# A change to a kernel

A Trainium2 kernel in Tile for eight cores. Each change is traced through the code before it is run; then its result is given, and at the end why.

## The inputs

From the reference program:

~~~python
kernel_name = 'mk_flamingo_gated_d1_seqx_r4_d19e44'
~~~

The reference program's inputs, by name, type and shape, before any split over the cores:

~~~text
x: bfloat16 [4, 512, 256]
ctx_768: bfloat16 [4, 1024, 192]
g_xattn: bfloat16 [1]
g_ffn: bfloat16 [1]
L0_xattn_Wq: bfloat16 [256, 256]
L0_xattn_bq: bfloat16 [256]
L0_xattn_Wk: bfloat16 [192, 256]
L0_xattn_bk: bfloat16 [256]
L0_xattn_Wv: bfloat16 [192, 256]
L0_xattn_bv: bfloat16 [256]
L0_xattn_Wo: bfloat16 [256, 256]
L0_xattn_bo: bfloat16 [256]
L0_ffn_norm_weight: bfloat16 [256]
L0_ffn_router_w: bfloat16 [8, 256]
L0_ffn_sw1: bfloat16 [256, 1024]
L0_ffn_sb1: bfloat16 [1024]
L0_ffn_sw2: bfloat16 [1024, 256]
L0_ffn_sb2: bfloat16 [256]
L0_ffn_ew1: bfloat16 [8, 256, 1024]
L0_ffn_eb1: bfloat16 [8, 1024]
L0_ffn_ew2: bfloat16 [8, 1024, 256]
L0_ffn_eb2: bfloat16 [8, 256]
~~~

## The kernel

This version passes the check below.

~~~python
import contextlib
import concourse.bass as bass
import concourse.tile as tile
from concourse import mybir
from concourse.masks import make_identity
BF = mybir.dt.bfloat16
F32 = mybir.dt.float32
I32 = mybir.dt.int32
U32 = mybir.dt.uint32
ACT = mybir.ActivationFunctionType
ALU = mybir.AluOpType
X = mybir.AxisListType.X
SCORE_LIMIT = 64.0
WHY = "the values are counts of at most 256 selected slots"
def input_shard_spec():
    return {
        "x": (("core_a", "core_b"), "hbm", None),
        "ctx_768": (("core_a", "core_b"), None, None),
    }
def kernel(tc, ins, outs):
    nc = tc.nc
    P = 128
    PE, AC, DV, PL = (mybir.EngineType.PE, mybir.EngineType.Activation, mybir.EngineType.DVE,
                      mybir.EngineType.Pool)
    V, A, G, T = nc.vector, nc.scalar, nc.gpsimd, nc.tensor
    with (
        tc.sbuf_pool(name="const", bufs=1) as cp,
        tc.sbuf_pool(name="wts", bufs=1) as wp,
        tc.sbuf_pool(name="work", bufs=1) as sb,
        tc.sbuf_pool(name="pp", bufs=6) as pp,
        tc.sbuf_pool(name="rot", bufs=3) as rot,
        tc.sbuf_pool(name="sl", bufs=1) as sl,
        tc.psum_pool(name="ps_s", bufs=2) as ps_s,
        tc.psum_pool(name="ps_o", bufs=1) as ps_o,
        tc.psum_pool(name="ps_h", bufs=2) as ps_h,
        tc.psum_pool(name="ps_m", bufs=1) as ps_m,
        tc.block(schedule_with_timeline_sim=True),
    ):
        x_sb = sb.tile([P, 2, 256], BF, name="x_sb")
        nc.sync.dma_start(out=x_sb[:], in_=ins["x"][0].rearrange("(t p) d -> p t d", p=P))
        ctx_sb = sb.tile([P, 8, 192], BF, name="ctx_sb")
        for n in range(2):
            nc.sync.dma_start(out=ctx_sb[:, 4 * n:4 * n + 4, :],
                              in_=ins["ctx_768"][0].rearrange("(p j) d -> p j d", j=8)[:, 4 * n:4 * n + 4, :])
        wk = cp.tile([96, 2, 256], BF, name="wk")
        nc.sync.dma_start(out=wk[:], in_=ins["L0_xattn_Wk"][:].rearrange("(k p) n -> p k n", p=96))
        brow0 = cp.tile([4, P], BF, name="brow0")
        nc.sync.dma_start(out=brow0[0:2, :], in_=ins["L0_xattn_bq"][:].rearrange("(r c) -> r c", c=P))
        nc.sync.dma_start(out=brow0[2:4, :], in_=ins["L0_xattn_bk"][:].rearrange("(r c) -> r c", c=P))
        wq = cp.tile([P, 2, 256], BF, name="wq")
        nc.sync.dma_start(out=wq[:], in_=ins["L0_xattn_Wq"][:].rearrange("(k p) n -> p k n", p=P))
        wv = cp.tile([96, 2, 256], BF, name="wv")
        nc.sync.dma_start(out=wv[:], in_=ins["L0_xattn_Wv"][:].rearrange("(k p) n -> p k n", p=96))
        gb = cp.tile([P, 2], BF, name="gb")
        nc.sync.dma_start(out=gb[:, 0:1], in_=ins["g_xattn"][:].partition_broadcast(P))
        nc.sync.dma_start(out=gb[:, 1:2], in_=ins["g_ffn"][:].partition_broadcast(P))
        brow = cp.tile([P, P], BF, name="brow")
        NB_SB1, NB_EB2, NB_BO, NB_BV, NB_SB2, NB_NW = 64, 72, 88, 90, 92, 94
        wo = cp.tile([P, 2, 280], BF, name="wo")
        rw8 = cp.tile([8, 256], BF, name="rw8")
        eb8 = cp.tile([8, 256], BF, name="eb8")
        nc.sync.dma_start(out=brow[NB_BO:NB_BO + 2, :], in_=ins["L0_xattn_bo"][:].rearrange("(r c) -> r c", c=P))
        nc.sync.dma_start(out=brow[NB_BV:NB_BV + 2, :], in_=ins["L0_xattn_bv"][:].rearrange("(r c) -> r c", c=P))
        nc.sync.dma_start(out=brow[NB_SB2:NB_SB2 + 2, :], in_=ins["L0_ffn_sb2"][:].rearrange("(r c) -> r c", c=P))
        nc.sync.dma_start(out=brow[NB_NW:NB_NW + 2, :],
                          in_=ins["L0_ffn_norm_weight"][:].rearrange("(r c) -> r c", c=P))
        nc.sync.dma_start(out=brow[0:64, :], in_=ins["L0_ffn_eb1"][:].rearrange("e (r c) -> (e r) c", c=P))
        nc.sync.dma_start(out=brow[64:72, :], in_=ins["L0_ffn_sb1"][:].rearrange("(r c) -> r c", c=P))
        nc.sync.dma_start(out=brow[72:88, :], in_=ins["L0_ffn_eb2"][:].rearrange("e (r c) -> (e r) c", c=P))
        nc.sync.dma_start(out=rw8[:], in_=ins["L0_ffn_router_w"][:, :])
        nc.sync.dma_start(out=eb8[:], in_=ins["L0_ffn_eb2"][:, :])
        nc.sync.dma_start(out=wo[:, :, 0:256], in_=ins["L0_xattn_Wo"][:].rearrange("(k p) n -> p k n", p=P))
        w1 = [wp.tile([P, 2, 1024], BF, name=f"w1_{e}") for e in range(9)]
        w2 = [wp.tile([P, 8, 256], BF, name=f"w2_{e}") for e in range(9)]
        nc.sync.dma_start(out=w1[8][:], in_=ins["L0_ffn_sw1"][:].rearrange("(k p) n -> p k n", p=P))
        nc.sync.dma_start(out=w2[8][:], in_=ins["L0_ffn_sw2"][:].rearrange("(k p) n -> p k n", p=P))
        for e in range(8):
            nc.sync.dma_start(out=w1[e][:], in_=ins["L0_ffn_ew1"][e].rearrange("(k p) n -> p k n", p=P))
            nc.sync.dma_start(out=w2[e][:], in_=ins["L0_ffn_ew2"][e].rearrange("(k p) n -> p k n", p=P))
        man0 = tc.manual_schedule(engines={PE, DV, PL})
        man0.__enter__()
        warm = sb.tile([P, 1], F32, name="warm")
        wz = cp.tile([P, 256], BF, name="wz")
        V.memset(wz[:], 0.0)
        V.memset(warm[:], 0.0)
        A.activation(warm[:], warm[:], ACT.Exp)
        V.memset(brow[96:P, :], 0.0)
        zl = cp.tile([P, 280], BF, name="zl")
        V.memset(zl[:], 0.0)
        mhalf = cp.tile([P, 1], F32, name="mhalf")
        G.memset(mhalf[:], -0.5)
        ident = cp.tile([P, P], BF, name="ident")
        make_identity(nc, ident[:])
        hm = cp.tile([P, 8], F32, name="hm")
        G.memset(hm[:], 1.0)
        G.affine_select(out=hm[:], in_=hm[:], compare_op=ALU.is_ge, fill=0.0, base=0,
                        pattern=[[-16, 8]], channel_multiplier=1)
        G.affine_select(out=hm[:], in_=hm[:], compare_op=ALU.is_ge, fill=0.0, base=15,
                        pattern=[[16, 8]], channel_multiplier=-1)
        iota8 = cp.tile([P, 8], F32, name="iota8")
        G.iota(iota8[:], pattern=[[1, 8]], base=0, channel_multiplier=0, allow_small_or_imprecise_dtypes=True)
        va = sb.tile([P, 8, 16, 17], BF, name="va")
        G.memset(va[:, :, :, 16:17], 1.0)
        wu_ps = ps_s.tile([P, 1024], F32, tag="S", name="wu_ps")
        for i in range(12):
            T.matmul(wu_ps[:, 0:256], lhsT=wz[:, 0:P], rhs=wz[:], start=True, stop=True)
        st = sb.tile([P, 2, 6], F32, name="st")
        mv = sb.tile([P, 2, 2], F32, name="mv")
        rstd = sb.tile([P, 2], F32, name="rstd")
        xh = sb.tile([P, 2, 256], BF, name="xh")
        def ln_stats(t):
            V.bn_stats(out=st[:, t, :], in_=x_sb[:, t, :])
            V.bn_aggr(out=mv[:, t, :], in_=st[:, t, :])
            V.tensor_scalar_add(out=rstd[:, t:t + 1], in0=mv[:, t, 1:2], scalar1=1e-5)
            G.tensor_tensor(out=rstd[:, t:t + 1], in0=rstd[:, t:t + 1], in1=mhalf[:], op=ALU.pow)
        def x_hat(t):
            V.tensor_scalar(out=xh[:, t, :], in0=x_sb[:, t, :], scalar1=mv[:, t, 0:1], scalar2=rstd[:, t:t + 1],
                            op0=ALU.subtract, op1=ALU.mult)
        ln_stats(0)
        x_hat(0)
        cT = sb.tile([96, 2, 1024], BF, name="cT")
        def c_tr(n, k):
            c_ps = (ps_h, ps_s)[n].tile([96, 512], BF, tag="hS"[n], name="c_ps")
            for j in range(4):
                T.transpose(c_ps[:, j * P:(j + 1) * P], ctx_sb[:, n * 4 + j, k * 96:(k + 1) * 96], ident[:])
            return c_ps
        def c_out(n, k, c_ps):
            (A.copy, V.tensor_copy)[k](out=cT[:, k, n * 512:(n + 1) * 512], in_=c_ps[:])
        kT = sb.tile([P, 2, 1024], BF, name="kT")
        qT = sb.tile([P, 2, 256], BF, name="qT")
        qz = sb.tile([P, 2, 16, P], BF, name="qz")
        bt = cp.tile([P, 4], F32, name="bt")
        def k_half(m, n, eng):
            k_ps = ps_h.tile([P, 512], F32, tag="h", name="k_ps")
            for k in range(2):
                T.matmul(k_ps[:], lhsT=wk[:, k, m * P:(m + 1) * P], rhs=cT[:, k, n * 512:(n + 1) * 512],
                         start=(k == 0), stop=(k == 1))
            if eng is A:
                A.activation(kT[:, m, n * 512:(n + 1) * 512], k_ps[:], ACT.Identity, bias=bt[:, 2 + m:3 + m])
            else:
                V.tensor_scalar_add(out=kT[:, m, n * 512:(n + 1) * 512], in0=k_ps[:], scalar1=bt[:, 2 + m:3 + m])
        xT = sb.tile([P, 2, 2, P], BF, name="xT")
        def x_tr(t):
            xT_ps = ps_m.tile([P, 2, P], BF, tag="m", name="xT_ps")
            for k in range(2):
                T.transpose(xT_ps[:, k, :], xh[:, t, k * P:(k + 1) * P], ident[:])
            V.tensor_copy(out=xT[:, t, :, :], in_=xT_ps[:])
        def q_proj(t, m):
            q_ps = ps_m.tile([P, P], F32, tag="m", name="q_ps")
            for k in range(2):
                T.matmul(q_ps[:], lhsT=wq[:, k, m * P:(m + 1) * P], rhs=xT[:, t, k, :], start=(k == 0), stop=(k == 1))
            V.tensor_scalar_add(out=qT[:, m, t * P:(t + 1) * P], in0=q_ps[:], scalar1=bt[:, m:m + 1])
        def q_mask(t, h, eng):
            eng.tensor_scalar_mul(out=qz[:, t, h, :], in0=qT[:, h // 8, t * P:(t + 1) * P],
                                  scalar1=hm[:, h % 8:h % 8 + 1])
        c00 = c_tr(0, 0)
        c_out(0, 0, c00)
        c01 = c_tr(0, 1)
        c_out(0, 1, c01)
        c10 = c_tr(1, 0)
        c_out(1, 0, c10)
        x_tr(0)
        c11 = c_tr(1, 1)
        bt_ps = ps_o.tile([P, 4], BF, tag="o", name="bt_ps")
        T.transpose(bt_ps[:], brow0[:], ident[0:4, 0:4])
        c_out(1, 1, c11)
        V.tensor_copy(out=bt[:], in_=bt_ps[:])
        k_half(0, 0, A)
        q_proj(0, 0)
        q_mask(0, 0, V)
        q_mask(0, 1, V)
        k_half(0, 1, A)
        iota_c = cp.tile([P, 256], BF, name="iota_c")
        G.iota(iota_c[:], pattern=[[1, 256]], base=0, channel_multiplier=0, allow_small_or_imprecise_dtypes=True)
        iota_b = cp.tile([P, P], BF, name="iota_b")
        G.iota(iota_b[:], pattern=[[1, P]], base=1, channel_multiplier=0, allow_small_or_imprecise_dtypes=True)
        tri = cp.tile([P, P], BF, name="tri")
        G.memset(tri[:], 1.0)
        G.affine_select(out=tri[:], in_=tri[:], compare_op=ALU.is_ge, fill=0.0, base=-1,
                        pattern=[[1, P]], channel_multiplier=-1)
        ones = cp.tile([P, P], BF, name="ones")
        last_const = G.memset(ones[:], 1.0)
        o_tiles = {}
        first_exp = []
        last_s = [None]
        def scores(t, h):
            m = h // 8
            s_ps = ps_s.tile([P, 8, P], F32, tag="S", name="s_ps")
            for j in range(8):
                last_s[0] = T.matmul(s_ps[:, j, :], lhsT=kT[:, m, j * P:(j + 1) * P], rhs=qz[:, t, h, :], start=True, stop=True)
            p_sb = pp.tile([P, 8, P], BF, tag="p", name="p_sb")
            first_exp.append(A.activation(p_sb[:], s_ps[:], ACT.Exp, scale=0.25))
            return p_sb
        zeroth = [scores(0, 0), scores(0, 1)]
        s_mark = last_s[0]
        ln_stats(1)
        man0.__exit__(None, None, None)
        for h in range(2, 8):
            q_mask(0, h, V)
        first_v = None
        def v_proj(g):
            nonlocal first_v
            with tc.issue_after(s_mark.ins):
                v_ps = ps_h.tile([P, 2, 256], F32, tag="h", name="v_ps")
                for j in range(2):
                    for k in range(2):
                        T.matmul(v_ps[:, j, :], lhsT=cT[:, k, (g * 2 + j) * P:(g * 2 + j + 1) * P], rhs=wv[:, k, :],
                                 start=(k == 0), stop=(k == 1))
            first_v = V.tensor_copy(out=va[:, g * 2:g * 2 + 2, :, 0:16], in_=v_ps[:].rearrange("p j (h d) -> p j h d", d=16))
        def av(t, h, p_sb):
            if h == 0:
                o_tiles[t] = (ps_o, ps_m)[t].tile([P, 280], F32, tag="om"[t], name="o_ps")
                T.matmul(o_tiles[t][:, 0:272], lhsT=zl[:, 0:P], rhs=zl[:, 0:272], start=True, stop=False,
                         skip_group_check=True)
            for j in range(8):
                T.matmul(o_tiles[t][:, h * 17:(h + 1) * 17], lhsT=p_sb[:, j, :], rhs=va[:, j, h, :], start=False,
                         stop=(h == 15 and j == 7), skip_group_check=True)
        at = sb.tile([P, 2, 256], BF, name="at")
        rl = sb.tile([P, 2, 16], F32, name="rl")
        aT = sb.tile([P, 2, 2, P], BF, name="aT")
        def norm_heads(t, half):
            ov = o_tiles[t][:, 0:272].rearrange("p (h d) -> p h d", d=17)[:, half * 8:half * 8 + 8, :]
            V.reciprocal(out=rl[:, t, half * 8:half * 8 + 8], in_=ov[:, :, 16])
            V.tensor_mul(out=at[:, t, half * P:(half + 1) * P].rearrange("p (h d) -> p h d", d=16),
                         in0=ov[:, :, 0:16],
                         in1=rl[:, t, half * 8:half * 8 + 8].unsqueeze(2).to_broadcast([P, 8, 16]))
        def select(t, half):
            V.copy_predicated(out=at[:, t, half * P:(half + 1) * P], mask=slow[:].to_broadcast([P, P]),
                              data=slow_at[:, t, half * P:(half + 1) * P])
        def attention(t, hooks, ps):
            for h in range(16):
                for f in hooks.get(h, ()):
                    f()
                if h + 2 < 16:
                    ps.append(scores(t, h + 2))
                if h >= 1:
                    with tc.issue_after(last_s[0].ins):
                        av(t, h - 1, ps[h - 1])
            av(t, 15, ps[15])
        def rest_q():
            k_half(1, 0, V)
            k_half(1, 1, V)
            q_proj(0, 1)
            for h in range(8, 16):
                q_mask(0, h, V)
            x_hat(1)
            x_tr(1)
            for m in range(2):
                q_proj(1, m)
            for h in range(16):
                q_mask(1, h, G)
        tg = cp.tile([P, 2], F32, name="tg")
        btf = cp.tile([P, 64], F32, name="btf")
        colb = cp.tile([P, 4], BF, name="colb")
        nwb = cp.tile([P, 2, 256], F32, name="nwb")
        rwf = cp.tile([8, 256], F32, name="rwf")
        r3 = cp.tile([8, 3, 256], BF, name="r3")
        rw3 = cp.tile([P, 2, 24], BF, name="rw3")
        woT = cp.tile([P, 2, 256], BF, name="woT")
        wrf = cp.tile([P, 2, 8], F32, name="wrf")
        xb = sb.tile([P, 2, 256], F32, name="xb")
        lb = sb.tile([P, 8], F32, name="lb")
        xrT = sb.tile([P, 2, 256], BF, name="xrT")
        lx = sb.tile([P, 3, 8], F32, name="lx")
        def weight_work():
            with tc.issue_after(first_exp[0].ins):
                A.activation(tg[:], gb[:], ACT.Exp, scale=2.0)
            V.tensor_scalar_add(out=tg[:], in0=tg[:], scalar1=1.0)
            V.reciprocal(out=tg[:], in_=tg[:])
            V.tensor_scalar(out=tg[:], in0=tg[:], scalar1=-2.0, scalar2=1.0, op0=ALU.mult, op1=ALU.add)
            xr_ps = ps_h.tile([P, 2, 2, P], BF, tag="h", name="xr_ps")
            for t in range(2):
                for k in range(2):
                    T.transpose(xr_ps[:, k, t, :], x_sb[:, t, k * P:(k + 1) * P], ident[:])
            V.tensor_copy(out=xrT[:], in_=xr_ps[:].rearrange("p k t c -> p k (t c)"))
            bc_ps = ps_h.tile([P, P], BF, tag="h", name="bc_ps")
            T.transpose(bc_ps[:], brow[:], ident[:])
            V.tensor_copy(out=btf[:], in_=bc_ps[:, 0:64])
            V.tensor_copy(out=colb[:], in_=bc_ps[:, NB_BO:NB_BO + 4])
            nw_ps = ps_h.tile([P, 4, P], F32, tag="h", name="nw_ps")
            for i, r in enumerate((NB_NW, NB_NW + 1, NB_SB2, NB_SB2 + 1)):
                T.matmul(nw_ps[:, i, :], lhsT=ident[:, r:r + 1].to_broadcast([P, P]), rhs=brow[:], start=True, stop=True)
            V.tensor_copy(out=nwb[:], in_=nw_ps[:].rearrange("p (a b) c -> p a (b c)", a=2))
            V.tensor_mul(out=rwf[:], in0=rw8[:], in1=nwb[0:8, 0, :])
            for i in range(3):
                V.tensor_copy(out=r3[:, i, :], in_=rwf[:])
                if i < 2:
                    V.tensor_sub(out=rwf[:], in0=rwf[:], in1=r3[:, i, :])
            r3_ps = ps_h.tile([P, 2, 3, 8], BF, tag="h", name="r3_ps")
            for k in range(2):
                for i in range(3):
                    T.transpose(r3_ps[:, k, i, :], r3[:, i, k * P:(k + 1) * P], ident[0:8, 0:8])
            V.tensor_copy(out=rw3[:], in_=r3_ps[:].rearrange("p k i e -> p k (i e)"))
            lx_ps = ps_h.tile([P, 3, 24], F32, tag="h", name="lx_ps")
            for i in range(3):
                for k in range(2):
                    T.matmul(lx_ps[:, i, :], lhsT=(xrT[:, k, i * P:(i + 1) * P] if i < 2 else ones[:]), rhs=rw3[:, k, :],
                             start=(k == 0), stop=(k == 1))
            V.reduce_sum(out=lx[:], in_=lx_ps[:].rearrange("p a (i e) -> p a e i", i=3), axis=X)
            wT_ps = ps_h.tile([P, 2, 2, P], BF, tag="h", name="wT_ps")
            for o in range(2):
                for k in range(2):
                    T.transpose(wT_ps[:, o, k, :], wo[:, k, o * P:(o + 1) * P], ident[:])
            V.tensor_copy(out=woT[:], in_=wT_ps[:].rearrange("p o k c -> p o (k c)"))
            wr_ps = ps_h.tile([P, 2, 24], F32, tag="h", name="wr_ps")
            for k in range(2):
                for o in range(2):
                    T.matmul(wr_ps[:, k, :], lhsT=woT[:, o, k * P:(k + 1) * P], rhs=rw3[:, o, :], start=(o == 0),
                             stop=(o == 1))
            V.reduce_sum(out=wrf[:], in_=wr_ps[:].rearrange("p k (i e) -> p k e i", i=3), axis=X)
            for i in range(3):
                V.tensor_copy(out=wo[:, :, 256 + 8 * i:264 + 8 * i], in_=wrf[:])
                if i < 2:
                    V.tensor_sub(out=wrf[:], in0=wrf[:], in1=wo[:, :, 256 + 8 * i:264 + 8 * i])
        def weight_late():
            be_ps = ps_h.tile([P, 280], F32, tag="h", name="be_ps")
            for k in range(2):
                T.matmul(be_ps[:], lhsT=colb[:, 2 + k:3 + k].to_broadcast([P, P]), rhs=wo[:, k, :], start=(k == 0), stop=False,
                         skip_group_check=True)
            for k in range(2):
                T.matmul(be_ps[:, 256:280], lhsT=colb[:, k:k + 1].to_broadcast([P, P]), rhs=rw3[:, k, :], start=False, stop=False,
                         skip_group_check=True)
                T.matmul(be_ps[:, k * P:(k + 1) * P], lhsT=ident[:, NB_BO + k:NB_BO + k + 1].to_broadcast([P, P]),
                         rhs=brow[:], start=False, stop=(k == 1), skip_group_check=True)
            for t in range(2):
                V.scalar_tensor_tensor(out=xb[:, t, :], in0=be_ps[:, 0:256], scalar=tg[:, 0:1], in1=x_sb[:, t, :],
                                       op0=ALU.mult, op1=ALU.add)
            V.reduce_sum(out=lb[:], in_=be_ps[:, 256:280].rearrange("p (i e) -> p e i", i=3), axis=X)
            for t in range(2):
                V.scalar_tensor_tensor(out=lx[:, t, :], in0=lb[:], scalar=tg[:, 0:1], in1=lx[:, t, :],
                                       op0=ALU.mult, op1=ALU.add)
        slow = sb.tile([P, 1], I32, name="slow")
        slow_at = sb.tile([P, 2, 256], BF, name="slow_at")
        with tc.issue_after(last_const.ins):
            G.memset(slow_at[:], 0.0)
        slow_v = []
        def guard():
            blk = cp.tile([P, 8, 16], BF, name="blk")
            with tc.issue_after(first_v.ins):
                V.tensor_copy(out=blk[:], in_=hm[:].unsqueeze(2).to_broadcast([P, 8, 16]))
            am = sb.tile([P, 2, 2], F32, name="am")
            V.tensor_reduce(out=am[:, 0, :], in_=kT[:], axis=X, op=ALU.max, apply_absolute_value=True)
            V.tensor_reduce(out=am[:, 1, :], in_=qT[:], axis=X, op=ALU.max, apply_absolute_value=True)
            ab = sb.tile([P, 2], BF, name="ab")
            V.tensor_mul(out=ab[:], in0=am[:, 0, :], in1=am[:, 1, :])
            bd_ps = ps_m.tile([P, 2], F32, tag="m", name="bd_ps")
            T.matmul(bd_ps[:], lhsT=blk[:].rearrange("p a b -> p (a b)"), rhs=ab[:], start=True, stop=True)
            ok = sb.tile([P, 2], BF, name="ok")
            V.tensor_scalar(out=ok[:], in0=bd_ps[:], scalar1=0.25, scalar2=SCORE_LIMIT, op0=ALU.mult, op1=ALU.is_le)
            ok_ps = ps_m.tile([P, 1], F32, tag="m", name="ok_ps")
            for m in range(2):
                T.matmul(ok_ps[:], lhsT=ones[:], rhs=ok[:, m:m + 1], start=(m == 0), stop=(m == 1))
            V.tensor_scalar(out=slow[:], in0=ok_ps[:], scalar1=255.5, scalar2=None, op0=ALU.is_lt)
            _, val = nc.values_load_multi_w_load_instructions(
                slow[0:1, 0:1], min_val=0, max_val=1, skip_runtime_bounds_check_because="the value is a comparison's result")
            slow_v.append(val[0])
        attention(0, {0: [lambda g=g: v_proj(g) for g in range(4)], 2: [rest_q], 3: [weight_work], 8: [guard]}, zeroth)
        x2 = sb.tile([P, 2, 256], F32, name="x2")
        xc = sb.tile([P, 2, 256], F32, name="xc")
        nb = sb.tile([P, 2, 256], BF, name="nb")
        nT = sb.tile([P, 2, 2, P], BF, name="nT")
        mm = sb.tile([P, 2, 2, 8], BF, name="mm")
        gm = sb.tile([P, 2, 2, 8], BF, name="gm")
        ci = sb.tile([P, 2, 2, 8], I32, name="ci")
        pk = sb.tile([P, 2, 8], F32, name="pk")
        pos = sb.tile([P, 2, 2], F32, name="pos")
        w12 = sb.tile([P, 2, 2], F32, name="w12")
        def sm(shape, dt, name, t):
            return sb.tile(shape, dt, name=f"{name}{t}")
        nb_op = {}
        def post(t, pool, tag, mpool, mtag):
            if t == 0:
                a_ps = pool.tile([P, P], BF, tag=tag, name="a_ps")
                T.transpose(a_ps[:], at[:, t, P:256], ident[:])
                V.tensor_copy(out=aT[:, t, 1, :], in_=a_ps[:])
            else:
                norm_heads(1, 1)
                select(1, 1)
                a_ps = pool.tile([P, 2, P], BF, tag=tag, name="a_ps")
                for k in range(2):
                    T.transpose(a_ps[:, k, :], at[:, t, k * P:(k + 1) * P], ident[:])
                V.tensor_copy(out=aT[:, t, :, :], in_=a_ps[:])
            yield
            y_ps = mpool.tile([P, 280], F32, tag=mtag, name="y_ps")
            for k in range(2):
                T.matmul(y_ps[:], lhsT=aT[:, t, k, :], rhs=wo[:, k, :], start=(k == 0), stop=(k == 1))
            V.scalar_tensor_tensor(out=x2[:, t, :], in0=y_ps[:, 0:256], scalar=tg[:, 0:1], in1=xb[:, t, :],
                                   op0=ALU.mult, op1=ALU.add)
            st2 = sm([P, 6], F32, "st2", t)
            mv2 = sm([P, 2], F32, "mv2", t)
            lg = sm([P, 8], F32, "lg", t)
            V.bn_stats(out=st2[:], in_=x2[:, t, :])
            V.reduce_sum(out=lg[:], in_=y_ps[:, 256:280].rearrange("p (i e) -> p e i", i=3), axis=X)
            V.bn_aggr(out=mv2[:], in_=st2[:])
            V.scalar_tensor_tensor(out=lg[:], in0=lg[:], scalar=tg[:, 0:1], in1=lx[:, t, :], op0=ALU.mult, op1=ALU.add)
            V.scalar_tensor_tensor(out=lg[:], in0=lx[:, 2, :], scalar=mv2[:, 0:1], in1=lg[:], op0=ALU.mult,
                                   op1=ALU.subtract, reverse1=True)
            u2 = sm([P, 1], F32, "u2", t)
            r2 = sm([P, 1], F32, "r2", t)
            V.tensor_scalar(out=u2[:], in0=mv2[:, 1:2], scalar1=1e-5, scalar2=1e-8, op0=ALU.add, op1=ALU.mult)
            mx = sm([P, 8], F32, "mx", t)
            ix = sm([P, 8], U32, "ix", t)
            V.max(out=mx[:], in_=lg[:])
            V.tensor_add(out=u2[:], in0=u2[:], in1=mv2[:, 1:2])
            G.tensor_tensor(out=r2[:], in0=u2[:], in1=mhalf[:], op=ALU.pow)
            V.max_index(out=ix[:], in_max=mx[:], in_values=lg[:])
            i8 = iota8[:].unsqueeze(1).to_broadcast([P, 2, 8])
            ib = ix[:, 0:2].unsqueeze(2).to_broadcast([P, 2, 8])
            V.tensor_tensor(out=mm[:, t, :, :], in0=i8, in1=ib, op=ALU.is_equal)
            V.tensor_tensor(out=gm[:, t, :, :], in0=i8, in1=ib, op=ALU.is_gt)
            mk = sm([P, 8], F32, "mk", t)
            mko = V.tensor_add(out=mk[:], in0=mm[:, t, 0, :], in1=mm[:, t, 1, :])
            with tc.issue_after(mko.ins):
                V.scalar_tensor_tensor(out=xc[:, t, :], in0=x2[:, t, :], scalar=mv2[:, 0:1], in1=nwb[:, 0, :],
                                       op0=ALU.subtract, op1=ALU.mult)
            yield
            r_ps = pool.tile([P, 3, 8], F32, tag=tag, name="r_ps")
            for i, (l, r) in enumerate(((ones, mm), (tri, mm), (ones, gm))):
                for k in range(2):
                    T.matmul(r_ps[:, i, :], lhsT=l[:], rhs=r[:, t, k, :], start=(k == 0), stop=(k == 1))
            V.tensor_scalar_max(out=ci[0:1, t, 0, :], in0=r_ps[0:1, 0, :], scalar1=1.0)
            V.scalar_tensor_tensor(out=pk[:, t, :], in0=r_ps[:, 1, :], scalar=1.0, in1=mk[:], op0=ALU.add, op1=ALU.mult)
            V.tensor_copy(out=ci[0:1, t, 1, :], in_=r_ps[0:1, 2, :])
            rk = sm([P, 3, 8], F32, "rk", t)
            V.tensor_copy(out=rk[:], in_=r_ps[:])
            nb_op[t] = V.tensor_scalar_mul(out=nb[:, t, :], in0=xc[:, t, :], scalar1=r2[:])
            yield
            n_ps = pool.tile([P, 2, P], BF, tag=tag, name="n_ps")
            for k in range(2):
                T.transpose(n_ps[:, k, :], nb[:, t, k * P:(k + 1) * P], ident[:])
            if t == 1:
                A.copy(out=nT[:, t, :, :], in_=n_ps[:])
            else:
                V.tensor_copy(out=nT[:, t, :, :], in_=n_ps[:])
            tmp = sm([P, 2, 8], F32, "tmp", t)
            V.tensor_add(out=rk[:, 0, :], in0=rk[:, 1, :], in1=rk[:, 2, :])
            V.tensor_mul(out=tmp[:], in0=mm[:, t, :, :], in1=rk[:, 0, :].unsqueeze(1).to_broadcast([P, 2, 8]))
            V.reduce_sum(out=pos[:, t, :], in_=tmp[:], axis=X)
            w = w12[:, t, :]
            nr = sm([P, 1], F32, "nr", t)
            V.tensor_scalar_mul(out=nr[:], in0=r2[:], scalar1=-1.0)
            A.activation(w, mx[:, 0:2], ACT.Exp, scale=nr[:])
            V.tensor_scalar_add(out=w, in0=w, scalar1=1.0)
            V.reciprocal(out=w, in_=w)
            V.scalar_tensor_tensor(out=nr[:], in0=w12[:, t, 0:1], scalar=1e-6, in1=w12[:, t, 1:2], op0=ALU.add,
                                   op1=ALU.add)
            V.reciprocal(out=nr[:], in_=nr[:])
            V.tensor_scalar_mul(out=w, in0=w, scalar1=nr[:])
        x2b = sb.tile([P, 2, 256], F32, name="x2b")
        mine = [sb.tile([P, 256], BF, name=f"mine{t}") for t in range(2)]
        every = [sb.tile([P, 8, 256], BF, name=f"every{t}") for t in range(2)]
        Ge = sb.tile([P, 2, 8, P], BF, name="Ge")
        Xe = sb.tile([P, 2, 8, 2, P], BF, name="Xe")
        eoS = [sb.tile([P, 8, 2, P], BF, name=f"eoS{t}") for t in range(2)]
        for t in range(2):
            with tc.issue_after(last_const.ins):
                G.memset(eoS[t][:], 0.0)
        eoT = [sb.tile([P, 2, 384], BF, name=f"eoT{t}") for t in range(2)]
        GT = sb.tile([P, 2, 2, P], BF, name="GT")
        wdT = sb.tile([8, 2, P], BF, name="wdT")
        eo = sb.tile([P, 2, 2, 256], BF, name="eo")
        hS = sb.tile([P, 2, 8, P], BF, name="hS")
        def bias_mm(out, r, n=P):
            T.matmul(out, lhsT=brow[:], rhs=ident[:, r:r + 1].to_broadcast([P, n]), start=True, stop=False)
        def shared_l1(t, g, ev):
            h_ps = ps_h.tile([P, 4, P], F32, tag="h", name="h_ps")
            for jj in range(4):
                j = g * 4 + jj
                bias_mm(h_ps[:, jj, :], NB_SB1 + j)
                for k in range(2):
                    T.matmul(h_ps[:, jj, :], lhsT=w1[8][:, k, j * P:(j + 1) * P], rhs=nT[:, t, k, :],
                             start=False, stop=(k == 1))
            if ev is A:
                A.activation(hS[:, t, g * 4:g * 4 + 4, :], h_ps[:], ACT.Relu)
            else:
                V.tensor_scalar_max(out=hS[:, t, g * 4:g * 4 + 4, :], in0=h_ps[:], scalar1=0.0)
        def shared_l2(t):
            y_ps = (ps_o, ps_m)[t].tile([P, 256], F32, tag="om"[t], name="ysh_ps")
            for j in range(8):
                T.matmul(y_ps[:], lhsT=hS[:, t, j, :], rhs=w2[8][:, j, :], start=(j == 0), stop=(j == 7))
            with tc.issue_after(nb_op[1].ins) if t == 1 else contextlib.nullcontext():
                V.scalar_tensor_tensor(out=x2b[:, t, :], in0=nwb[:, 1, :], scalar=tg[:, 1:2], in1=x2[:, t, :],
                                       op0=ALU.mult, op1=ALU.add)
            V.scalar_tensor_tensor(out=x2b[:, t, :], in0=y_ps[:], scalar=tg[:, 1:2], in1=x2b[:, t, :],
                                   op0=ALU.mult, op1=ALU.add)
        def gather(t, evs, e2s=range(4)):
            for e2 in e2s:
                x_ps = ps_h.tile([P, 2, 2, P], F32, tag="h", name="x_ps")
                for i in range(2):
                    e = 2 * e2 + i
                    V.tensor_scalar(out=Ge[:, t, e, :], in0=iota_b[:], scalar1=pk[:, t, e:e + 1], scalar2=None,
                                    op0=ALU.is_equal)
                    for k in range(2):
                        T.matmul(x_ps[:, i, k, :], lhsT=nb[:, t, k * P:(k + 1) * P], rhs=Ge[:, t, e, :], start=True,
                                 stop=True)
                if evs[e2 % 2] is A:
                    A.copy(out=Xe[:, t, 2 * e2:2 * e2 + 2, :, :], in_=x_ps[:])
                else:
                    V.tensor_copy(out=Xe[:, t, 2 * e2:2 * e2 + 2, :, :], in_=x_ps[:])
        regs = {}
        def load_counts(t):
            _, cnt = nc.values_load_multi_w_load_instructions(
                ci[0:1, t, 0, :], engines=[PE, DV, AC], min_val=1, max_val=P,
                skip_runtime_bounds_check_because=WHY)
            _, offs = nc.values_load_multi_w_load_instructions(
                ci[0:1, t, 1, :], engines=[PL, DV], min_val=0, max_val=256,
                skip_runtime_bounds_check_because=WHY)
            r = {"off": offs}
            for name, eng, base, step in (("pe_r", T, 0, []), ("pe_b", T, 8, None), ("dv_2", V, 0, [(P, 2)]),
                                          ("dv_4", V, 8, [(P, 4)]), ("ac_1", A, 0, []), ("ac_4", A, 8, [(P, 4)])):
                r[name] = [eng.shape_register(16 * t + base + e) for e in range(8)]
                for g in range(2):
                    es = range(4 * g, 4 * g + 4)
                    eng.move_shape([r[name][e] for e in es],
                                   [[(0, cnt[e])] if step is None else [(1, cnt[e])] + step for e in es])
            regs[t] = r
        def bias_dyn(t, out, r, e):
            T.matmul(out.shape_from_register(regs[t]["pe_r"][e]), lhsT=brow[:],
                     rhs=ident[:, r:r + 1].to_broadcast([P, P]).shape_from_register(regs[t]["pe_b"][e]),
                     start=True, stop=False)
        hid = {}
        def expert_l1(t, e, ev, col=False):
            r = regs[t]
            n = r["pe_r"][e]
            h = hid[t, e] = rot.tile([P, 8, P], BF, tag=f"hR{t}", name="hR")
            h_ps = ps_s.tile([P, 8, P], F32, tag="S", name="h_ps")
            for j in range(8):
                if j >= 4 or not col:
                    bias_dyn(t, h_ps[:, j, :], e * 8 + j, e)
                for k in range(2):
                    T.matmul(h_ps[:, j, :].shape_from_register(n), lhsT=w1[e][:, k, j * P:(j + 1) * P],
                             rhs=Xe[:, t, e, k, :].shape_from_register(n), start=(j < 4 and col and k == 0), stop=(k == 1))
            if ev is not A:
                V.tensor_scalar_max(out=h[:, 4:8, :].shape_from_register(r["dv_4"][e]),
                                    in0=h_ps[:, 4:8, :].shape_from_register(r["dv_4"][e]), scalar1=0.0)
            if not col:
                A.activation(h[:, 0:4, :].shape_from_register(r["ac_4"][e]),
                             h_ps[:, 0:4, :].shape_from_register(r["ac_4"][e]), ACT.Relu)
            for j in range(4 if col else 0):
                A.activation(h[:, j, :].shape_from_register(r["ac_1"][e]),
                             h_ps[:, j, :].shape_from_register(r["ac_1"][e]), ACT.Relu,
                             bias=btf[:, e * 8 + j:e * 8 + j + 1])
            if ev is A:
                A.activation(h[:, 4:8, :].shape_from_register(r["ac_4"][e]),
                             h_ps[:, 4:8, :].shape_from_register(r["ac_4"][e]), ACT.Relu)
        def expert_l2(t, e, copy):
            r = regs[t]
            n = r["pe_r"][e]
            h = hid[t, e]
            if e % 2:
                eo_ps = ps_o.tile([P, 2, P], F32, tag="o", name="eo_ps")
            else:
                eo_ps = ps_m.tile([P, 2, P], F32, tag="m", name="eo_ps")
            for oh in range(2):
                for j in range(8):
                    T.matmul(eo_ps[:, oh, :].shape_from_register(n), lhsT=w2[e][:, j, oh * P:(oh + 1) * P],
                             rhs=h[:, j, :].shape_from_register(n), start=(j == 0), stop=(j == 7))
            V.tensor_copy(out=eoS[t][:, e, :, :].shape_from_register(r["dv_2"][e]),
                          in_=eo_ps[:].shape_from_register(r["dv_2"][e]))
            copy.tensor_copy(out=eoT[t][:, :, bass.ds(r["off"][e], P)], in_=eoS[t][:, e, :, :])
        def combine_w(t):
            g12 = sm([P, 2, 256], BF, "g12", t)
            for i in range(2):
                V.tensor_scalar(out=g12[:, i, :], in0=iota_c[:], scalar1=pos[:, t, i:i + 1],
                                scalar2=w12[:, t, i:i + 1], op0=ALU.is_equal, op1=ALU.mult)
            wd = sm([P, 2, 8], BF, "wd", t)
            V.tensor_mul(out=wd[:], in0=mm[:, t, :, :], in1=w12[:, t, :].unsqueeze(2).to_broadcast([P, 2, 8]))
            gt_ps = ps_h.tile([P, 3, P], F32, tag="h", name="gt_ps")
            for i in range(2):
                T.matmul(gt_ps[0:8, 2, :], lhsT=wd[:, i, :], rhs=ident[:], start=(i == 0), stop=(i == 1))
            for c in range(2):
                for i in range(2):
                    T.matmul(gt_ps[:, c, :], lhsT=g12[:, i, c * P:(c + 1) * P], rhs=ident[:], start=(i == 0),
                             stop=(i == 1))
            V.tensor_copy(out=GT[:, t, :, :], in_=gt_ps[:, 0:2, :])
            V.tensor_copy(out=wdT[:, t, :], in_=gt_ps[0:8, 2, :])
        def combine_t(t):
            et_ps = ps_h.tile([P, 2, 256], BF, tag="h", name="et_ps")
            for c in range(2):
                for oh in range(2):
                    T.transpose(et_ps[:, c, oh * P:(oh + 1) * P], eoT[t][:, oh, c * P:(c + 1) * P], ident[:])
            V.tensor_copy(out=eo[:, t, :, :], in_=et_ps[:])
        def combine_y(t):
            y_ps = ps_m.tile([P, 256], F32, tag="m", name="yr_ps")
            T.matmul(y_ps[:], lhsT=wdT[:, t, :], rhs=eb8[:], start=True, stop=False)
            for c in range(2):
                T.matmul(y_ps[:], lhsT=GT[:, t, c, :], rhs=eo[:, t, c, :], start=False, stop=(c == 1))
            V.scalar_tensor_tensor(out=mine[t][:], in0=y_ps[:], scalar=tg[:, 1:2], in1=x2b[:, t, :],
                                   op0=ALU.mult, op1=ALU.add)
        ov = outs[0].rearrange("b (hf t p) d -> p (b hf) t d", hf=2, t=2, p=P)
        def exchange(t):
            with tc.collective(replica_groups=[list(range(8))], shared_outs=[every[t][:]], sems=1) as cc:
                (recv,) = cc.sems
                cc.remote_dma_broadcast_einops(every[t][:], mine[t][:], remote_sem=recv, repeat="R p f -> S p R f")
                cc.wait_inc(recv, 16, acquire=[every[t][:]])
            for i, eng in enumerate((nc.sync, nc.scalar if t == 1 else nc.sync)):
                eng.dma_start(out=ov[:, 4 * i:4 * i + 4, t], in_=every[t][:, 4 * i:4 * i + 4, :])
        def tr_half0(t, pool, tag):
            a_ps = pool.tile([P, P], BF, tag=tag, name="a_ps")
            T.transpose(a_ps[:], at[:, t, 0:P], ident[:])
            V.tensor_copy(out=aT[:, t, 0, :], in_=a_ps[:])
        first = [scores(1, 0), scores(1, 1)]
        with tc.issue_after(last_s[0].ins):
            weight_late()
        with tc.If(slow_v[0] != 0):
            for t in range(2):
                for m in range(2):
                    with tc.For_i(0, 8, 1) as hh:
                        f_ps = ps_s.tile([P, 1024], F32, tag="S", name="f_ps")
                        for n in range(2):
                            T.matmul(f_ps[:, n * 512:(n + 1) * 512],
                                     lhsT=qz[:, t, bass.ds(hh + m * 8, 1), :].rearrange("p a b -> p (a b)"),
                                     rhs=kT[:, m, n * 512:(n + 1) * 512], start=True, stop=True)
                        f_sc = sl.tile([P, 1024], F32, name="f_sc")
                        f_mx = sl.tile([P, 1], F32, name="f_mx")
                        f_l = sl.tile([P, 1], F32, name="f_l")
                        V.tensor_scalar(out=f_sc[:], in0=f_ps[:], scalar1=0.25, scalar2=-10000.0, op0=ALU.mult,
                                        op1=ALU.max)
                        V.tensor_scalar_min(out=f_sc[:], in0=f_sc[:], scalar1=10000.0)
                        V.reduce_max(out=f_mx[:], in_=f_sc[:], axis=X)
                        V.tensor_scalar_mul(out=f_mx[:], in0=f_mx[:], scalar1=-1.0)
                        f_p = sl.tile([P, 8, P], BF, name="f_p")
                        A.activation(f_p[:].rearrange("p a b -> p (a b)"), f_sc[:], ACT.Exp, bias=f_mx[:],
                                     accum_out=f_l[:])
                        f_t = ps_h.tile([P, 8, P], BF, tag="h", name="f_t")
                        for j in range(8):
                            T.transpose(f_t[:, j, :], f_p[:, j, :], ident[:])
                        f_pt = sl.tile([P, 8, P], BF, name="f_pt")
                        V.tensor_copy(out=f_pt[:], in_=f_t[:])
                        f_o = ps_m.tile([P, 16], F32, tag="m", name="f_o")
                        for j in range(8):
                            T.matmul(f_o[:], lhsT=f_pt[:, j, :],
                                     rhs=va[:, j, bass.ds(hh + m * 8, 1), 0:16].rearrange("p a b -> p (a b)"),
                                     start=(j == 0), stop=(j == 7))
                        V.reciprocal(out=f_l[:], in_=f_l[:])
                        V.tensor_scalar_mul(out=slow_at[:, t, bass.ds((hh + m * 8) * 16, 16)], in0=f_o[:],
                                            scalar1=f_l[:])
        norm_heads(0, 0)
        select(0, 0)
        norm_heads(0, 1)
        select(0, 1)
        tr_half0(0, ps_h, "h")
        attention(1, {2: [lambda: list(post(0, ps_h, "h", ps_o, "o"))], 13: [lambda: norm_heads(1, 0), lambda: select(1, 0)]}, first)
        gather(0, (V, V))
        with tc.manual_schedule(engines={PE, AC}):
            load_counts(0)
            p1 = post(1, ps_h, "h", ps_o, "o")
            next(p1)
            expert_l1(0, 0, A)
            next(p1)
            expert_l1(0, 1, A)
            expert_l2(0, 0, G)
            expert_l1(0, 2, A)
            expert_l2(0, 1, G)
            shared_l1(0, 0, A)
            shared_l1(0, 1, A)
            next(p1)
            expert_l2(0, 2, G)
            expert_l1(0, 3, A)
            shared_l2(0)
            expert_l1(0, 4, A)
            expert_l2(0, 3, G)
            list(p1)
            expert_l1(0, 5, A)
            expert_l2(0, 4, G)
            gather(1, (A, V), (0, 1))
            expert_l1(0, 6, V)
            expert_l2(0, 5, G)
            gather(1, (A, V), (2, 3))
            expert_l1(0, 7, V)
            expert_l2(0, 6, G)
            shared_l1(1, 0, A)
            shared_l1(1, 1, V)
            load_counts(1)
            expert_l1(1, 0, V)
            expert_l2(0, 7, V)
            shared_l2(1)
            combine_w(0)
            expert_l1(1, 1, V)
            combine_t(0)
            expert_l2(1, 0, G)
            expert_l1(1, 2, V)
            combine_y(0)
            expert_l2(1, 1, G)
            for e in range(3, 8):
                expert_l1(1, e, V)
                expert_l2(1, e - 1, G)
                if e == 4:
                    combine_w(1)
            expert_l2(1, 7, V)
            combine_t(1)
            combine_y(1)
        exchange(0)
        exchange(1)
~~~

## The check

Each version is built for the chip and then run in the instruction-level simulator with its race detector on. The run must end, and the outputs must be finite and agree with the reference within bounds. A version can fail by a data race, a semaphore race, a deadlock, NaN or inf, wrong values, a read of memory that it has not written, or a refusal by the build. The simulator fills memory that was never written with NaN and refuses most reads of bytes that still belong to an earlier tile. Tile gives a tile its slot at its first write; tiles of one tag take their slots in the order in which the code first writes them, while other ready work may be reordered; a deadlock over slots is found when the kernel is built.

## Change 1, to the kernel above

~~~diff
--- before.py
+++ after.py
@@ -250,7 +250,7 @@
             for h in range(16):
                 q_mask(1, h, G)
         tg = cp.tile([P, 2], F32, name="tg")
-        btf = cp.tile([P, 64], F32, name="btf")
+        btf = cp.tile([P, 72], F32, name="btf")
         colb = cp.tile([P, 4], BF, name="colb")
         nwb = cp.tile([P, 2, 256], F32, name="nwb")
         rwf = cp.tile([8, 256], F32, name="rwf")
@@ -275,7 +275,7 @@
             V.tensor_copy(out=xrT[:], in_=xr_ps[:].rearrange("p k t c -> p k (t c)"))
             bc_ps = ps_h.tile([P, P], BF, tag="h", name="bc_ps")
             T.transpose(bc_ps[:], brow[:], ident[:])
-            V.tensor_copy(out=btf[:], in_=bc_ps[:, 0:64])
+            V.tensor_copy(out=btf[:], in_=bc_ps[:, 0:72])
             V.tensor_copy(out=colb[:], in_=bc_ps[:, NB_BO:NB_BO + 4])
             nw_ps = ps_h.tile([P, 4, P], F32, tag="h", name="nw_ps")
             for i, r in enumerate((NB_NW, NB_NW + 1, NB_SB2, NB_SB2 + 1)):
@@ -460,20 +460,21 @@
         wdT = sb.tile([8, 2, P], BF, name="wdT")
         eo = sb.tile([P, 2, 2, 256], BF, name="eo")
         hS = sb.tile([P, 2, 8, P], BF, name="hS")
-        def bias_mm(out, r, n=P):
-            T.matmul(out, lhsT=brow[:], rhs=ident[:, r:r + 1].to_broadcast([P, n]), start=True, stop=False)
         def shared_l1(t, g, ev):
             h_ps = ps_h.tile([P, 4, P], F32, tag="h", name="h_ps")
             for jj in range(4):
                 j = g * 4 + jj
-                bias_mm(h_ps[:, jj, :], NB_SB1 + j)
                 for k in range(2):
                     T.matmul(h_ps[:, jj, :], lhsT=w1[8][:, k, j * P:(j + 1) * P], rhs=nT[:, t, k, :],
-                             start=False, stop=(k == 1))
-            if ev is A:
-                A.activation(hS[:, t, g * 4:g * 4 + 4, :], h_ps[:], ACT.Relu)
-            else:
-                V.tensor_scalar_max(out=hS[:, t, g * 4:g * 4 + 4, :], in0=h_ps[:], scalar1=0.0)
+                             start=(k == 0), stop=(k == 1))
+            for jj in range(4):
+                j = g * 4 + jj
+                b = btf[:, NB_SB1 + j:NB_SB1 + j + 1]
+                if ev is A:
+                    A.activation(hS[:, t, j, :], h_ps[:, jj, :], ACT.Relu, bias=b)
+                else:
+                    V.tensor_scalar(out=hS[:, t, j, :], in0=h_ps[:, jj, :], scalar1=b, scalar2=0.0, op0=ALU.add,
+                                    op1=ALU.max)
         def shared_l2(t):
             y_ps = (ps_o, ps_m)[t].tile([P, 256], F32, tag="om"[t], name="ysh_ps")
             for j in range(8):
@@ -498,6 +499,20 @@
                 else:
                     V.tensor_copy(out=Xe[:, t, 2 * e2:2 * e2 + 2, :, :], in_=x_ps[:])
         regs = {}
+        def gather_dyn(t):
+            r = regs[t]
+            for e2 in range(4):
+                x_ps = ps_h.tile([P, 2, 2, P], F32, tag="h", name="x_ps")
+                for i in range(2):
+                    e = 2 * e2 + i
+                    n = r["pe_r"][e]
+                    for k in range(2):
+                        T.matmul(x_ps[:, i, k, :].shape_from_register(n), lhsT=nb[:, t, k * P:(k + 1) * P],
+                                 rhs=Ge[:, t, e, :].shape_from_register(n), start=True, stop=True)
+                for i in range(2):
+                    e = 2 * e2 + i
+                    V.tensor_copy(out=Xe[:, t, e, :, :].shape_from_register(r["dv_2"][e]),
+                                  in_=x_ps[:, i, :, :].shape_from_register(r["dv_2"][e]))
         def load_counts(t):
             _, cnt = nc.values_load_multi_w_load_instructions(
                 ci[0:1, t, 0, :], engines=[PE, DV, AC], min_val=1, max_val=P,
@@ -646,47 +661,52 @@
             load_counts(0)
             p1 = post(1, ps_h, "h", ps_o, "o")
             next(p1)
-            expert_l1(0, 0, A)
+            expert_l1(0, 0, A, True)
             next(p1)
-            expert_l1(0, 1, A)
+            expert_l1(0, 1, A, True)
             expert_l2(0, 0, G)
-            expert_l1(0, 2, A)
+            expert_l1(0, 2, A, True)
             expert_l2(0, 1, G)
             shared_l1(0, 0, A)
+            next(p1)
+            expert_l1(0, 3, V, True)
+            expert_l2(0, 2, G)
+            list(p1)
+            load_counts(1)
             shared_l1(0, 1, A)
-            next(p1)
-            expert_l2(0, 2, G)
-            expert_l1(0, 3, A)
+            expert_l1(0, 4, V, True)
+            expert_l2(0, 3, G)
+            gather_dyn(1)
             shared_l2(0)
-            expert_l1(0, 4, A)
-            expert_l2(0, 3, G)
-            list(p1)
-            expert_l1(0, 5, A)
+            expert_l1(0, 5, V, True)
             expert_l2(0, 4, G)
-            gather(1, (A, V), (0, 1))
-            expert_l1(0, 6, V)
+            expert_l1(0, 6, V, True)
             expert_l2(0, 5, G)
-            gather(1, (A, V), (2, 3))
-            expert_l1(0, 7, V)
+            shared_l1(1, 0, A)
+            expert_l1(0, 7, V, True)
             expert_l2(0, 6, G)
-            shared_l1(1, 0, A)
             shared_l1(1, 1, V)
-            load_counts(1)
-            expert_l1(1, 0, V)
+            expert_l1(1, 0, V, True)
             expert_l2(0, 7, V)
+            combine_w(0)
+            expert_l1(1, 1, V, True)
             shared_l2(1)
-            combine_w(0)
-            expert_l1(1, 1, V)
+            expert_l2(1, 0, G)
             combine_t(0)
-            expert_l2(1, 0, G)
-            expert_l1(1, 2, V)
+            expert_l1(1, 2, V, True)
+            expert_l2(1, 1, G)
             combine_y(0)
-            expert_l2(1, 1, G)
-            for e in range(3, 8):
-                expert_l1(1, e, V)
-                expert_l2(1, e - 1, G)
-                if e == 4:
-                    combine_w(1)
+            expert_l1(1, 3, V, True)
+            expert_l2(1, 2, G)
+            combine_w(1)
+            expert_l1(1, 4, V, True)
+            expert_l2(1, 3, G)
+            expert_l1(1, 5, V, True)
+            expert_l2(1, 4, G)
+            expert_l1(1, 6, V, True)
+            expert_l2(1, 5, G)
+            expert_l1(1, 7, V)
+            expert_l2(1, 6, G)
             expert_l2(1, 7, V)
             combine_t(1)
             combine_y(1)
~~~

### Trace

1. The diff, hunk by hunk.
   - `btf` grows from [128,64] to [128,72] fp32, and its copy takes `bc_ps[:, 0:72]`.
   - `bias_mm` goes. `shared_l1` starts its PSUM group at k == 0 and adds the bias during evacuation, per jj, on ACT or DVE. It touches `h_ps` (tag "h", one bank), `btf` columns 64..71 and `hS`.
   - `gather_dyn(t)` is new. It reads `nb`, `Ge`, `pe_r` and `dv_2`, and writes `x_ps` (tag "h", one bank) and `Xe`.
   - The schedule changes. `col=True` goes to all but the last `expert_l1`, `load_counts(1)` moves earlier, both `gather(1, ...)` calls go, `gather_dyn(1)` enters, and the shared and combine calls shift.

2. `btf`. Does column 64+j hold sb1? `brow[64:72, :]` is loaded from `L0_ffn_sb1` as eight rows of 128, and `T.transpose(bc_ps[:], brow[:], ident[:])` puts row 64+j into column 64+j, partition c. `bc_ps` has 128 columns, so 0:72 is inside it. `colb` still reads 88..91. The extra 32 bytes per partition are negligible, and rows 96..127 of `brow` are zeroed by a memset. The values are the right ones, written before use.

3. `shared_l1` arithmetic. At jj=0 the matmuls have k=0 start True and k=1 stop True, and the same holds at jj=1 and jj=3. The four groups share one 2 KiB bank, and each `start` clears the whole bank's bits. The Trainium skill's PSUM page says the data is kept and only the bits are cleared. Each group finishes before the next starts, since matmuls run in program order, so no partial sum is lost. One engine evacuates each call: ACT with a [128,1] fp32 bias, or DVE with add then max and one PSUM input. Both forms are legal, and both compute relu(x + b).

4. `expert_l1(..., True)`. For j=0 and j=3, k=0 starts the group and no bias matmul runs. For j=4 and j=7, `bias_dyn` starts it and k only accumulates. Blocks 0..3 fill the first bank of `h_ps`, 4..7 the second. ACT reads the first bank through `ac_1`, whose shape is [(1,cnt)], with bias `btf[:, e*8+j]`, giving column 0 for e=0, j=0 and column 59 for e=7, j=3. With `ev` V, DVE reads the second bank, so the two engines stay in different banks. `ac_1` was already set by `load_counts`. L2 reads only cnt columns of `h` through `pe_r`, so the unwritten tail of `hR` is not consumed.

5. `load_counts(1)`, moved. Are the counts ready? `ci[0:1, 1, 0, :]` and `ci[0:1, 1, 1, :]` are written in the third segment of `post(1)`. The first two `next(p1)` calls run the segments up to the second yield, the third `next(p1)` runs the `r_ps` segment, and `list(p1)` runs the remainder. `load_counts(1)` comes after all of them, so the loads follow their writers. `nT[:, 1]` is also written in that remainder, ahead of `shared_l1(1, 0, A)`. `nb_op[1]` exists before `shared_l2(1)`.

6. `gather_dyn(1)`, operands. `nb[:, 1]` is written by `nb_op[1]`. `n = r["pe_r"][e]` gives cnt columns, at most 128, and `dv_2` is [(1,cnt),(128,2)], which matches `Xe[:, t, e, :, :]` and `x_ps[:, i, :, :]`. The four groups are single matmuls with start and stop, within one bank. Only cnt columns of `Xe` are written, and `expert_l1` reads cnt columns through `pe_r`.

7. `gather_dyn(1)`, `Ge`. Who writes `Ge[:, 1, e, :]` before `rhs=Ge[:, t, e, :].shape_from_register(n)`? In the code the only writer is `V.tensor_scalar(out=Ge[:, t, e, :], in0=iota_b[:], ..., op0=ALU.is_equal)` inside `gather`. After the change `gather` is called once, as `gather(0, (V, V))`, which writes `Ge[:, 0, 0..7, :]`. Both `gather(1, ...)` calls are removed, and no hunk adds a comparison to `post`: its last segment still ends at `V.tensor_scalar_mul(out=w, ...)`. `gather_dyn` contains matmuls and copies only. So the t=1 half of `Ge`, 8 × 128 bf16 per partition, has no writer.

8. What the read delivers. `Ge` is one tile of a bufs=1 pool with its own name, and its slot is taken at the t=0 writes, so the allocator has a home for it and the missing half causes no wait. Nothing else is placed under its name, so those bytes keep the simulator's NaN fill. For e2=0, i=0, k=0, cnt is at least 1 (`tensor_scalar_max ... scalar1=1.0`), so at least one column of NaN enters the PE as the moving operand. The product in `x_ps` is NaN on all 128 partitions, `Xe[:, 1, 0, 0, :]` takes it, and `expert_l1(1, 0, V, True)` would carry it through relu to `eoS[1]`, `eoT[1]`, `combine_y(1)` and `mine[1]`.

9. Does anything fail earlier? The tag order around "h" has `shared_l1(0, 1, A)`, then four `x_ps` tiles, each freed by two DVE copies after its matmuls. The "o" and "m" tiles alternate by expert, with `shared_l2(0)` on "o" and `shared_l2(1)` and `combine_y` on "m", each evacuated by DVE work whose inputs come earlier in PE order. No cycle shows. `eoT[1]` copies stay in expert order. `combine_w(1)` follows `list(p1)`, so `pos` and `w12` are present.

10. Weighing. The bias change, the early counts and the bank split hold up. The certain fault, on every schedule, is the unwritten `Ge[:, 1]`. It can be named as a never-written read, but the stated behaviour is a NaN fill with refusal only for bytes of an earlier tile, so the forecast is that the run meets NaN at the first `gather_dyn(1)` matmul or its product. The never-written-read label is the close alternative.

Verdict before the run: it produces NaN or inf (chance of passing: 3 in 100).

### Result

The version read memory that it had not written, or went out of bounds.

~~~text
concourse.bass_interp.WorkerFailure: Worker process crashed during simulation: 1 (exit code 1), 2 (exit code 1), 3 (exit code 1), 4 (exit code 1), 5 (exit code 1), 6 (exit code 1), 7 (exit code 1), 8 (exit code 1)
Worker 1 raised RuntimeError: Attempt to read data for sbuf tensor Ge_804 (id: 110) accessed memory that's uninitialized
(The other workers' errors are in this exception's `raised`, and on stderr.)
~~~

## Why change 1 failed

Another version passed the same check. Against the failing version:

~~~diff
--- before.py
+++ after.py
@@ -506,6 +506,8 @@
                 for i in range(2):
                     e = 2 * e2 + i
                     n = r["pe_r"][e]
+                    V.tensor_scalar(out=Ge[:, t, e, :], in0=iota_b[:], scalar1=pk[:, t, e:e + 1], scalar2=None,
+                                    op0=ALU.is_equal)
                     for k in range(2):
                         T.matmul(x_ps[:, i, k, :].shape_from_register(n), lhsT=nb[:, t, k * P:(k + 1) * P],
                                  rhs=Ge[:, t, e, :].shape_from_register(n), start=True, stop=True)
~~~

The change removes `gather(1, (A, V), (0, 1))` and `gather(1, (A, V), (2, 3))`. `gather` held the only write of `Ge`, the `V.tensor_scalar(out=Ge[:, t, e, :], in0=iota_b[:], ..., op0=ALU.is_equal)`. The remaining call, `gather(0, (V, V))`, fills `Ge[:, 0]` alone. `gather_dyn(1)` then reads `rhs=Ge[:, t, e, :].shape_from_register(n)` with t = 1. `n` covers at least 1 column, since the counts pass `tensor_scalar_max` with 1.0. Nothing has written those 8 × 128 bf16 elements per partition. The simulator refuses the read: "sbuf tensor Ge_804 ... memory that's uninitialized". The message names the tensor and not the instruction; no other printed line reads `Ge[:, 1]`, so the first matmul of `gather_dyn(1)` is the likely one.

The repair puts the comparison back ahead of the two matmuls for each e, writing all 128 columns. `pk[:, 1]` is ready, because `post(1)` is exhausted before `gather_dyn(1)`. This cures the fault: the selection matrix is computed again. The deciding rule, that a read needs an earlier write, comes from the check and the message. A chip would be harmed too: the matmul would multiply `nb` by whatever bytes lie in SBUF, so the second token tile's expert inputs would be wrong (not run).

The trace in hindsight. The cause was right, the predicted failure kind was not: the trace forecast NaN, and the run ended at an uninitialized read. Step 7 decided the case by listing the writers of `Ge`.

Step 8 is false in "at least one column of NaN enters the PE": the simulator stopped at the read, so no product formed. Step 10 is false in "refusal only for bytes of an earlier tile": bytes never written are refused as well, as the check's own list of failures says.

The passing version keeps the bias change, the early `load_counts(1)` and the new order, so the doubts closed in steps 2 to 6 and 9 are settled for the simulator. No second fault was named, and no step rested on left-out lines.

To carry over. When a helper is replaced by a variant that reads the same intermediate tile, check that every slice the variant reads, here `Ge[:, 1]`, still has a writer after the old calls are removed.
